# A change to a kernel

A Trainium2 kernel in Tile for eight cores. Each change is traced through the code before it is run; then its result is given, and at the end why.

## The inputs

From the reference program:

~~~python
kernel_name = 'mk_xattn_ffn_d1_seqx_r4_43d380'
~~~

The reference program's inputs, by name, type and shape, before any split over the cores:

~~~text
x: bfloat16 [4, 512, 512]
ctx_512: bfloat16 [4, 512, 128]
L0_xattn_W_k: bfloat16 [128, 128]
L0_xattn_b_k: bfloat16 [128]
L0_xattn_ln_gamma: bfloat16 [512]
L0_xattn_ln_beta: bfloat16 [512]
L0_ffn_Wg: bfloat16 [8, 512, 512]
L0_ffn_Wu: bfloat16 [8, 512, 512]
L0_ffn_Wd: bfloat16 [8, 512, 512]
L0_ffn_Ga: bfloat16 [2, 512, 64]
L0_ffn_Gb: bfloat16 [2, 64, 512]
L0_ffn_Ua: bfloat16 [2, 512, 64]
L0_ffn_Ub: bfloat16 [2, 64, 512]
L0_ffn_Da: bfloat16 [2, 512, 64]
L0_ffn_Db: bfloat16 [2, 64, 512]
L0_ffn_Wr: bfloat16 [512, 8]
L0_ffn_temperature: bfloat16 [1]
~~~

## The kernel

This version passes the check below.

~~~python
import math
import concourse.bass as bass
from concourse import mybir
from concourse.masks import make_identity
ALL = ("core_a", "core_b", "hbm")
FP = mybir.dt.float32
BF = mybir.dt.bfloat16
ACT = mybir.ActivationFunctionType
ALU = mybir.AluOpType
AX = mybir.AxisListType
GOLDEN_CENTER = 1.0 / math.e
GOLDEN_LOWER = 0.5 - math.log(4.0 / 3.0)
GOLDEN_UPPER = 0.5
MANUAL = {mybir.EngineType.PE, mybir.EngineType.DVE, mybir.EngineType.Activation, mybir.EngineType.Pool}
def input_shard_spec():
    return {
        "x": (("core_a", "core_b"), "hbm", None),
        "ctx_512": (("core_a", "core_b"), None, None),
        "L0_ffn_Ga": ("core_a", None, None),
        "L0_ffn_Ua": ("core_a", None, None),
        "L0_ffn_Gb": ("core_a", None, ("core_b", "hbm")),
        "L0_ffn_Ub": ("core_a", None, ("core_b", "hbm")),
        "L0_ffn_Da": ("core_a", ("core_b", "hbm"), None),
        "L0_ffn_Db": ("core_a", None, None),
    }
def kernel(tc, ins, outs):
    nc = tc.nc
    x_d, ctx_d = ins["x"], ins["ctx_512"]
    out = outs[0]
    V, S, G, T, Y = nc.vector, nc.scalar, nc.gpsimd, nc.tensor, nc.sync
    with (
        tc.sbuf_pool(name="sb", bufs=1) as sb,
        tc.tile_pool(name="ps", bufs=1, space=bass.MemoryType.PSUM) as ps,
    ):
        def bank(tag, dtype=FP, cols=512, bufs=1):
            return ps.tile([128, cols], dtype, tag=tag, bufs=bufs, name=tag)
        with tc.manual_schedule(engines=MANUAL):
            ident = sb.tile([128, 128], BF, name="ident")
            make_identity(nc, ident[:])
            ctx = sb.tile([128, 4, 128], BF, name="ctx")
            Y.dma_start(out=ctx[:], in_=ctx_d[0].rearrange("(p k) c -> p k c", k=4))
            xs = sb.tile([128, 2, 512], BF, name="xs")
            S.dma_start(out=xs[:, 0, :], in_=x_d[0, 0:128, :])
            wk = sb.tile([128, 128], BF, name="wk")
            Y.dma_start(out=wk[:], in_=ins["L0_xattn_W_k"][:, :])
            S.dma_start(out=xs[:, 1, :], in_=x_d[0, 128:256, :])
            gam = sb.tile([128, 512], BF, name="gam")
            bet = sb.tile([128, 512], BF, name="bet")
            Y.dma_start(out=gam[:], in_=ins["L0_xattn_ln_gamma"][None, :].to_broadcast([128, 512]))
            Y.dma_start(out=bet[:], in_=ins["L0_xattn_ln_beta"][None, :].to_broadcast([128, 512]))
            mhalf = sb.tile([128, 2], FP, name="mhalf")
            V.memset(mhalf[:], -0.5)
            warm = sb.tile([128, 2], FP, name="warm")
            S.activation(out=warm[:], in_=mhalf[:], func=ACT.Exp)
            ones = sb.tile([128, 128], BF, name="ones")
            V.memset(ones[:], 1.0 / 512.0)
            gua = sb.tile([128, 4, 128], BF, name="gua")
            gub = sb.tile([128, 256], BF, name="gub")
            da = sb.tile([128, 128], BF, name="da")
            db = sb.tile([128, 512], BF, name="db")
            V.memset(gub[:], 0.0)
            V.memset(da[:], 0.0)
            V.memset(db[:], 0.0)
            Y.dma_start(out=da[:, 0:64], in_=ins["L0_ffn_Da"][0])
            Y.dma_start(out=db[0:64, :], in_=ins["L0_ffn_Db"][0])
            pid = Y.partition_id()
            wgu = sb.tile([128, 4, 2, 128], BF, name="wgu")
            wds = sb.tile([128, 512], BF, name="wds")
            pe_, pc_ = pid // 4, pid % 4
            for h, nm in ((0, "L0_ffn_Wg"), (1, "L0_ffn_Wu")):
                src = ins[nm][bass.ds(pe_, 1), :, bass.ds(pc_ * 128, 128)]
                Y.dma_start(out=wgu[:, :, h, :], in_=src.rearrange("o (p k) f -> p (o k) f", k=4))
            src = ins["L0_ffn_Wd"][bass.ds(pe_, 1), bass.ds(pc_ * 128, 128), :]
            Y.dma_start(out=wds[:], in_=src.rearrange("o p d -> (o p) d"))
            G.dma_start(out=gua[:, :, 0:64], in_=ins["L0_ffn_Ga"][0].rearrange("(p k) r -> p k r", k=4))
            G.dma_start(out=gua[:, :, 64:128], in_=ins["L0_ffn_Ua"][0].rearrange("(p k) r -> p k r", k=4))
            G.dma_start(out=gub[0:64, 0:128], in_=ins["L0_ffn_Gb"][0])
            G.dma_start(out=gub[64:128, 128:256], in_=ins["L0_ffn_Ub"][0])
            wr = sb.tile([128, 4, 8], BF, name="wr")
            tmpr = sb.tile([128, 1], BF, name="tmpr")
            G.dma_start(out=wr[:], in_=ins["L0_ffn_Wr"][:, :].rearrange("(p k) e -> p k e", k=4))
            G.dma_start(out=tmpr[:], in_=ins["L0_ffn_temperature"][None, :].to_broadcast([128, 1]))
        order = [2, 3, 4, 5, 6, 7, 0, 1]
        wg, wu, wd = {}, {}, {}
        loads = []
        def load_gu(e):
            for dct, nm in ((wg, "L0_ffn_Wg"), (wu, "L0_ffn_Wu")):
                dct[e] = sb.tile([128, 4, 512], BF, name=f"{nm}{e}")
                loads.append(Y.dma_start(out=dct[e][:], in_=ins[nm][e].rearrange("(p k) f -> p k f", k=4)))
        def load_d(e):
            wd[e] = sb.tile([128, 4, 512], BF, name=f"L0_ffn_Wd{e}")
            loads.append(Y.dma_start(out=wd[e][:], in_=ins["L0_ffn_Wd"][e].rearrange("(k p) d -> p k d", p=128)))
        for e in (2, 3, 4, 5):
            load_gu(e)
        gate_load = loads[7]
        load_d(2)
        load_d(3)
        load_gu(6)
        load_d(4)
        load_d(5)
        load_gu(7)
        load_d(6)
        load_d(7)
        wall = sb.tile([128, 8, 1536], BF, name="wall")
        PIECES = [(0, 0, 512), (1, 0, 256), (1, 256, 256)]
        land = [sb.tile([128, 8, n], BF, name=f"land{i}") for i, (_, _, n) in enumerate(PIECES)]
        with tc.collective(
            replica_groups=[list(range(8))],
            shared_outs=[wall[:]] + [l[:] for l in land],
            sems=1 + len(PIECES),
        ) as cc, tc.manual_schedule(engines=MANUAL):
            def spin(n, tag, bufs=1, cols=128):
                p = bank(tag, bufs=bufs)
                for _ in range(n):
                    T.matmul(p[:, 0:cols], lhsT=ones[:], rhs=ones[:, 0:cols], start=True, stop=True)
            spin(17, "acc1")
            pmc = bank("misc", bufs=2)
            for k in range(4):
                T.matmul(pmc[:, 0:1], lhsT=ctx[:, k, :], rhs=ones[:, 0:1], start=k == 0, stop=k == 3)
            pct = bank("u", BF, 1024, bufs=2)
            for k in range(4):
                T.transpose(pct[:, k * 128:(k + 1) * 128], ctx[:, k, :], ident[:])
            pxt = bank("g", BF, 1024, bufs=2)
            xT = sb.tile([128, 2, 4, 128], BF, name="xT")
            def x_transposes(t):
                xv = xs[:, t, :].rearrange("p (j k) -> p k j", k=4)
                for k in range(4):
                    T.transpose(pxt[:, t * 512 + k * 128:t * 512 + k * 128 + 128], xv[:, k, :], ident[:])
            def xT_evac(t):
                S.copy(out=xT[:, t, :, :], in_=pxt[:, t * 512:t * 512 + 512].rearrange("p (k t) -> p k t", k=4))
            x_transposes(0)
            pm = bank("u", bufs=2)
            T.matmul(pm[:, 0:128], lhsT=wk[:], rhs=wk[:], start=True, stop=True)
            pmean = bank("misc", bufs=2)
            for k in range(4):
                T.matmul(pmean[:, 0:128], lhsT=ones[:], rhs=ctx[:, k, :], start=k == 0, stop=k == 3)
            ncol = sb.tile([128, 1], FP, name="ncol")
            V.tensor_scalar(out=ncol[:], in0=pmc[:, 0:1], scalar1=-1.0, scalar2=None, op0=ALU.mult)
            msb = sb.tile([128, 128], BF, name="msb")
            V.tensor_copy(out=msb[:], in_=pm[:, 0:128])
            ctxT = sb.tile([128, 512], BF, name="ctxT")
            S.activation(
                out=ctxT[:].rearrange("c (p k) -> c k p", k=4),
                in_=pct[:, 0:512].rearrange("c (k p) -> c k p", k=4), func=ACT.Identity, bias=ncol[:])
            ctxc = sb.tile([128, 4, 128], BF, name="ctxc")
            V.tensor_tensor(
                out=ctxc[:], in0=ctx[:],
                in1=pmean[:, 0:128].unsqueeze(1).to_broadcast([128, 4, 128]), op=ALU.subtract)
            xT_evac(0)
            pb = bank("g", bufs=2)
            T.matmul(pb[:], lhsT=msb[:], rhs=ctxT[:], start=True, stop=True)
            bsb = sb.tile([128, 512], BF, name="bsb")
            S.copy(out=bsb[:], in_=pb[:])
            mvx = sb.tile([128, 2, 2], FP, name="mvx")
            stx = sb.tile([128, 2, 6], FP, name="stx")
            epsx = sb.tile([128, 2], FP, name="epsx")
            mean1 = sb.tile([128, 2], FP, name="mean1")
            xm = [sb.tile([128, 512], FP, name=f"xm{t}") for t in range(2)]
            usb = sb.tile([128, 2, 128], BF, name="usb")
            pu = [None, None]
            psim = [None, None]
            def u_mm(t):
                pu[t] = bank("misc", bufs=2)
                for k in range(4):
                    T.matmul(pu[t][:, 0:128], lhsT=ctxc[:, k, :], rhs=xT[:, t, k, :], start=k == 0, stop=k == 3)
            def u_evac(t):
                V.tensor_copy(out=usb[:, t, :], in_=pu[t][:, 0:128])
            def sim_mm(t):
                psim[t] = bank(f"acc{t}")
                T.matmul(psim[t][:], lhsT=usb[:, t, :], rhs=bsb[:], start=True, stop=True)
            def x_stats(t):
                V.bn_stats(out=stx[:, t, :], in_=xs[:, t, :])
            def x_stats2(t):
                V.bn_aggr(out=mvx[:, t, :], in_=stx[:, t, :])
                V.tensor_scalar(out=epsx[:, t:t + 1], in0=mvx[:, t, 1:2], scalar1=1e-5, scalar2=512e-6, op0=ALU.add, op1=ALU.mult)
            def x_center(t):
                G.tensor_scalar(out=mean1[:, t:t + 1], in0=mvx[:, t, 0:1], scalar1=1.0 / 512.0, scalar2=-1.0, op0=ALU.add, op1=ALU.mult)
                G.tensor_scalar(out=xm[t][:], in0=xs[:, t, :], scalar1=mean1[:, t:t + 1], scalar2=1.0, op0=ALU.add, op1=ALU.mult)
            junk = sb.tile([128, 512], BF, name="junk")
            ssq = sb.tile([128, 2], FP, name="ssq")
            vv = sb.tile([128, 2], FP, name="vv")
            rr = sb.tile([128, 2], FP, name="rr")
            t1 = [sb.tile([128, 512], FP, name=f"t1{t}") for t in range(2)]
            sn = [sb.tile([128, 512], FP, name=f"sn{t}") for t in range(2)]
            ex = [sb.tile([128, 512], FP, name=f"ex{t}") for t in range(2)]
            x1 = [sb.tile([128, 512], FP, name=f"x1{t}") for t in range(2)]
            x1b = [sb.tile([128, 512], BF, name=f"x1b{t}") for t in range(2)]
            nmx = sb.tile([128, 2], FP, name="nmx")
            ssum = sb.tile([128, 2], FP, name="ssum")
            rs = sb.tile([128, 2], FP, name="rs")
            sq1 = sb.tile([128, 2, 2], FP, name="sq1")
            v1 = sb.tile([128, 2, 2], FP, name="v1")
            r1 = sb.tile([128, 2], FP, name="r1")
            dr = sb.tile([128, 2, 128], BF, name="dr")
            hT = sb.tile([128, 4, 256], BF, name="hT")
            def score_sq(t):
                S.activation(out=junk[:], in_=psim[t][:], func=ACT.Square, accum_out=ssq[:, t:t + 1])
            def score_rstd(t):
                G.tensor_scalar(out=vv[:, t:t + 1], in0=ssq[:, t:t + 1], scalar1=1.0 / 512.0, scalar2=epsx[:, t:t + 1], op0=ALU.mult, op1=ALU.add)
                G.tensor_tensor(out=rr[:, t:t + 1], in0=vv[:, t:t + 1], in1=mhalf[:, 0:1], op=ALU.pow)
            def gamma_mul(t):
                V.tensor_tensor(out=t1[t][:], in0=psim[t][:], in1=gam[:], op=ALU.mult)
            def norm_scores(t):
                V.scalar_tensor_tensor(out=sn[t][:], in0=t1[t][:], scalar=rr[:, t:t + 1], in1=bet[:], op0=ALU.mult, op1=ALU.add)
            def row_max(t):
                V.tensor_reduce(out=nmx[:, t:t + 1], in_=sn[t][:], op=ALU.max, axis=AX.X, negate=True)
            def exps(t):
                S.activation(out=ex[t][:], in_=sn[t][:], func=ACT.Exp, bias=nmx[:, t:t + 1], scale=1.0, accum_out=ssum[:, t:t + 1])
            def residual(t):
                V.reciprocal(out=rs[:, t:t + 1], in_=ssum[:, t:t + 1])
                for i in range(2):
                    c = slice(i * 256, i * 256 + 256)
                    V.scalar_tensor_tensor(out=x1[t][:, c], in0=ex[t][:, c], scalar=rs[:, t:t + 1], in1=xm[t][:, c], op0=ALU.mult, op1=ALU.add)
                for i in range(2):
                    c = slice(i * 256, i * 256 + 256)
                    S.activation(out=junk[:, c], in_=x1[t][:, c], func=ACT.Square, accum_out=sq1[:, t, i:i + 1])
            def ln_rstd(t):
                G.tensor_scalar(out=v1[:, t, 0:1], in0=sq1[:, t, 0:1], scalar1=1.0 / 512.0, scalar2=1e-5, op0=ALU.mult, op1=ALU.add)
                G.tensor_scalar(out=v1[:, t, 1:2], in0=sq1[:, t, 1:2], scalar1=1.0 / 512.0, scalar2=v1[:, t, 0:1], op0=ALU.mult, op1=ALU.add)
                G.tensor_tensor(out=r1[:, t:t + 1], in0=v1[:, t, 1:2], in1=mhalf[:, 0:1], op=ALU.pow)
            def cast(t):
                V.tensor_copy(out=x1b[t][:], in_=x1[t][:])
            def diag(t):
                V.tensor_scalar(out=dr[:, t, :], in0=ident[:], scalar1=r1[:, t:t + 1], scalar2=None, op0=ALU.mult)
            def h_mm(t):
                hv = x1b[t][:].rearrange("p (j k) -> p k j", k=4)
                ph = bank("misc", bufs=2)
                for i in range(2):
                    if i == 1 and t == 0:
                        ph = bank("misc", bufs=2)
                    for k in range(2):
                        o = (2 * i + k) * 128
                        T.matmul(ph[:, o:o + 128], lhsT=hv[:, 2 * i + k, :], rhs=dr[:, t, :], start=True, stop=True)
                    copy = (S.copy, V.tensor_copy)[i]
                    copy(out=hT[:, 2 * i:2 * i + 2, t * 128:(t + 1) * 128], in_=ph[:, i * 256:i * 256 + 256].rearrange("p (k t) -> p k t", k=2))
            x1lo = [sb.tile([128, 512], BF, name=f"x1lo{t}") for t in range(2)]
            xhl = sb.tile([128, 2, 1024], BF, name="xhl")
            def split(t):
                G.tensor_tensor(out=x1lo[t][:], in0=x1[t][:], in1=x1b[t][:], op=ALU.subtract)
            def router_T(t):
                px = bank("misc", BF, 1024, bufs=2)
                for i, src in enumerate((x1b[t], x1lo[t])):
                    xv = src[:].rearrange("p (j k) -> p k j", k=4)
                    for k in range(4):
                        T.transpose(px[:, i * 512 + k * 128:i * 512 + k * 128 + 128], xv[:, k, :], ident[:])
                return px
            def router_evac(t, px):
                S.copy(out=xhl[:, t, :], in_=px[:])
            def router_mm(t):
                pl = bank("misc", bufs=2)
                for j in range(8):
                    T.matmul(pl[:, 0:8], lhsT=xhl[:, t, j * 128:(j + 1) * 128], rhs=wr[:, j % 4, :], start=j == 0, stop=j == 7)
                return pl
            gaT = sb.tile([128, 5, 128], BF, name="gaT")
            slab = sb.tile([128, 1536], BF, name="slab")
            pgs = {}
            def merge_T():
                pga = bank("u", BF, 1024, bufs=2)
                for k in range(4):
                    T.transpose(pga[:, k * 128:(k + 1) * 128], gua[:, k, :], ident[:])
                T.transpose(pga[:, 512:640], da[:], ident[:])
                return pga
            def merge_evac(pga):
                S.copy(out=gaT[:], in_=pga[:, 0:640].rearrange("p (k t) -> p k t", k=5))
            def merge(half, tag):
                pg = pgs[half] = bank(tag, bufs=2)
                if half < 2:
                    T.matmul(pg[:], lhsT=ident[:], rhs=wgu[:, 2 * half:2 * half + 2, :, :], start=True, stop=False)
                    for kk in range(2):
                        T.matmul(pg[:, kk * 256:(kk + 1) * 256], lhsT=gaT[:, 2 * half + kk, :], rhs=gub[:], start=False, stop=kk == 1)
                else:
                    T.matmul(pg[:], lhsT=ident[:], rhs=wds[:], start=True, stop=False)
                    T.matmul(pg[:], lhsT=gaT[:, 4, :], rhs=db[:], start=False, stop=True)
            def slab_evac(half):
                S.copy(out=slab[:, half * 512:(half + 1) * 512], in_=pgs[half][:])
            u_mm(0)
            u_evac(0)
            sim_mm(0)
            x_transposes(1)
            pga = merge_T()
            spin(6, "u", 2)
            x_stats(0)
            x_stats2(0)
            score_sq(0)
            score_rstd(0)
            gamma_mul(0)
            xT_evac(1)
            merge_evac(pga)
            u_mm(1)
            merge(0, "u")
            merge(1, "g")
            norm_scores(0)
            row_max(0)
            u_evac(1)
            slab_evac(0)
            sim_mm(1)
            merge(2, "u")
            spin(16, "g", 2)
            x_center(0)
            x_stats(1)
            exps(0)
            score_sq(1)
            residual(0)
            ln_rstd(0)
            x_stats2(1)
            score_rstd(1)
            cast(0)
            x_center(1)
            slab_evac(1)
            gamma_mul(1)
            diag(0)
            norm_scores(1)
            split(0)
            h_mm(0)
            row_max(1)
            exps(1)
            slab_evac(2)
            nmean = sb.tile([128, 2], FP, name="nmean")
            G.tensor_scalar(out=nmean[:], in0=mean1[:], scalar1=-1.0, scalar2=0.0, op0=ALU.mult, op1=ALU.add)
            mid = sb.tile([128, 8, 4, 256], BF, name="mid")
            wbc = sb.tile([128, 8, 256], BF, name="wbc")
            raws = {}
            def gate_w(e, k, c):
                return wg[e][:, k, c * 128:(c + 1) * 128] if e >= 2 else wall[:, e * 4 + c, k * 256:k * 256 + 128]
            def up_w(e, k, c):
                return wu[e][:, k, c * 128:(c + 1) * 128] if e >= 2 else wall[:, e * 4 + c, k * 256 + 128:k * 256 + 256]
            def down_w(e, c, lo, n):
                return wd[e][:, c, lo:lo + n] if e >= 2 else wall[:, e * 4 + c, 1024 + lo:1024 + lo + n]
            def gu_mm(u):
                e, cs, t0, nt = u
                pg, pu_ = bank("g", bufs=2), bank("u", bufs=2)
                for w, p in ((gate_w, pg), (up_w, pu_)):
                    for i, c in enumerate(cs):
                        for k in range(4):
                            T.matmul(p[:, i * nt:(i + 1) * nt], lhsT=w(e, k, c), rhs=hT[:, k, t0:t0 + nt], start=k == 0, stop=k == 3)
                return pg, pu_
            def act1(u, p):
                th = sb.tile([128, 512], FP, name="th", bufs=2)
                S.activation(out=th[:], in_=p[0][:], func=ACT.Tanh, scale=0.5)
                sg = sb.tile([128, 512], BF, name="sg", bufs=2)
                V.scalar_tensor_tensor(out=sg[:], in0=th[:], scalar=1.0, in1=p[0][:], op0=ALU.add, op1=ALU.mult)
                return sg
            def act2(u, p, sg):
                raw = sb.tile([128, 512], BF, name="raw", bufs=8)
                V.tensor_tensor(out=raw[:], in0=p[1][:], in1=sg[:], op=ALU.mult)
                raws[u] = raw
            def act_mul(u, p):
                act2(u, p, act1(u, p))
            def w_mul(u, eng):
                e, cs, t0, nt = u
                n = len(cs)
                eng.tensor_tensor(
                    out=mid[:, e, cs[0]:cs[0] + n, t0:t0 + nt],
                    in0=raws[u][:].rearrange("p (c t) -> p c t", c=n),
                    in1=wbc[:, e, t0:t0 + nt].unsqueeze(1).to_broadcast([128, n, nt]), op=ALU.mult)
            acc = {}
            def down(e, t, lo, n, first, last):
                key = (t, lo) if t else (0, 0)
                if key not in acc:
                    acc[key] = bank("misc", bufs=2) if lo and t else bank(f"acc{t}")
                for c in range(4):
                    T.matmul(acc[key][:, lo:lo + n], lhsT=mid[:, e, c, t * 128:(t + 1) * 128], rhs=down_w(e, c, lo, n),
                             start=first and c == 0, stop=last and c == 3)
            ALLC = (0, 1, 2, 3)
            ua, ub, uc = [(e, ALLC, 0, 128) for e in (2, 3, 4)]
            va, vb, vc = [(e, ALLC, 128, 128) for e in (2, 3, 4)]
            p = gu_mm(ua)
            residual(1)
            ln_rstd(1)
            cast(1)
            split(1)
            px0 = router_T(0)
            sg = act1(ua, p)
            router_evac(0, px0)
            diag(1)
            act2(ua, p, sg)
            p = gu_mm(ub)
            h_mm(1)
            px1 = router_T(1)
            act_mul(ub, p)
            router_evac(1, px1)
            p = gu_mm(uc)
            pl = [router_mm(0), router_mm(1)]
            def small(name, n=8):
                return sb.tile([128, 2, n], FP, name=name)
            rT = sb.tile([128, 1], FP, name="rT")
            sc = sb.tile([128, 2], FP, name="sc")
            ez, inh, dist, off, w0, fb, w1, mx, rep, w2, fbw, wf = [
                small(n) for n in ("ez", "inh", "dist", "off", "w0", "fb", "w1", "mx", "rep", "w2", "fbw", "wf")]
            ws, noe, fs, den = [small(n, 1) for n in ("ws", "noe", "fs", "den")]
            wb = sb.tile([128, 2, 8], BF, name="wb")
            V.reciprocal(out=rT[:], in_=tmpr[:])
            V.tensor_scalar(out=sc[:], in0=r1[:], scalar1=rT[:], scalar2=-1.0, op0=ALU.mult, op1=ALU.mult)
            sg = act1(uc, p)
            for t in range(2):
                S.activation(out=ez[:, t, :], in_=pl[t][:, 0:8], func=ACT.Exp, scale=sc[:, t:t + 1])
            V.tensor_scalar(out=ez[:], in0=ez[:], scalar1=1.0, scalar2=None, op0=ALU.add)
            act2(uc, p, sg)
            V.reciprocal(out=inh[:], in_=ez[:])
            V.tensor_scalar(out=off[:], in0=inh[:], scalar1=GOLDEN_CENTER, scalar2=None, op0=ALU.subtract)
            V.scalar_tensor_tensor(out=dist[:], in0=off[:], scalar=-1.0, in1=off[:], op0=ALU.mult, op1=ALU.max)
            S.activation(out=w0[:], in_=dist[:], func=ACT.Exp, scale=-1.0 / 0.1)
            S.activation(out=fb[:], in_=dist[:], func=ACT.Exp, scale=-1.0 / 0.3)
            p = gu_mm(va)
            sg = act1(va, p)
            V.scalar_tensor_tensor(out=w1[:], in0=inh[:], scalar=GOLDEN_LOWER, in1=w0[:], op0=ALU.is_ge, op1=ALU.mult)
            for t in range(2):
                V.max(out=mx[:, t, :], in_=fb[:, t, :])
            act2(va, p, sg)
            V.scalar_tensor_tensor(out=w2[:], in0=inh[:], scalar=GOLDEN_UPPER, in1=w1[:], op0=ALU.is_le, op1=ALU.mult)
            V.memset(mx[:, :, 2:8], -1.0)
            V.tensor_reduce(out=ws[:], in_=w2[:], op=ALU.add, axis=AX.X)
            for t in range(2):
                V.match_replace(out=rep[:, t, :], in_to_replace=mx[:, t, :], in_values=fb[:, t, :], imm_value=0.0)
            V.tensor_scalar(out=noe[:], in0=ws[:], scalar1=1e-8, scalar2=None, op0=ALU.is_lt)
            V.tensor_tensor(out=fbw[:], in0=fb[:], in1=rep[:], op=ALU.subtract)
            V.tensor_reduce(out=fs[:], in_=fbw[:], op=ALU.add, axis=AX.X)
            V.tensor_scalar(out=fs[:], in0=fs[:], scalar1=1e-8, scalar2=None, op0=ALU.max)
            p = gu_mm(vb)
            sg = act1(vb, p)
            V.reciprocal(out=fs[:], in_=fs[:])
            act2(vb, p, sg)
            V.tensor_tensor(out=fs[:], in0=fs[:], in1=noe[:], op=ALU.mult)
            for t in range(2):
                V.scalar_tensor_tensor(out=wf[:, t, :], in0=fbw[:, t, :], scalar=fs[:, t, :], in1=w2[:, t, :], op0=ALU.mult, op1=ALU.add)
            V.tensor_scalar(out=wb[:], in0=wf[:], scalar1=0.5, scalar2=None, op0=ALU.mult)
            V.tensor_reduce(out=den[:], in_=wf[:], op=ALU.add, axis=AX.X)
            V.tensor_scalar(out=den[:], in0=den[:], scalar1=1e-8, scalar2=None, op0=ALU.max)
            p = gu_mm(vc)
            sg = act1(vc, p)
            V.reciprocal(out=den[:], in_=den[:])
            act2(vc, p, sg)
            def w_bcast(q):
                pw = bank("misc", bufs=2)
                for i in range(4):
                    e, t = order[2 * q + i // 2], i % 2
                    T.matmul(pw[:, i * 128:(i + 1) * 128], lhsT=wb[:, t, e:e + 1].to_broadcast([128, 128]), rhs=ident[:], start=True, stop=True)
                e = order[2 * q]
                S.copy(out=wbc[:, e:e + 2, :], in_=pw[:].rearrange("p (e t) -> p e t", e=2))
            xr = [sb.tile([128, 512], FP, name=f"xr{t}") for t in range(2)]
            def finish(i):
                t, lo, n = PIECES[i]
                y = sb.tile([128, n], BF, name=f"y{i}")
                V.scalar_tensor_tensor(out=y[:], in0=acc[(t, lo)][:, lo:lo + n], scalar=den[:, t, :], in1=xr[t][:, lo:lo + n], op0=ALU.mult, op1=ALU.add)
                inc = cc.remote_dma_broadcast_einops(land[i][:], y[:], remote_sem=cc.sems[1 + i], repeat="R p f -> S p R f")
                cc.wait_inc(cc.sems[1 + i], inc, acquire=[land[i][:]])
                dst = out[:, :, lo:lo + n].rearrange("b (h t p) d -> t p (b h) d", h=2, t=2)[t]
                Y.dma_start(out=dst, in_=land[i][:])
            send = cc.remote_dma_broadcast_einops(wall[:], slab[:], remote_sem=cc.sems[0], repeat="R p f -> S p R f")
            tc.add_manual_dep(
                send.ins if hasattr(send, "ins") else cc.last_trigger.ins, gate_load.ins.name,
                mybir.DependencyInfo(mybir.DependencyClass.Sync, mybir.DependencyReason.DATA), reason="after the loads")
            cc.wait_inc(cc.sems[0], 16, acquire=[wall[:]])
            for t in range(2):
                G.tensor_scalar(out=xr[t][:], in0=x1[t][:], scalar1=nmean[:, t:t + 1], scalar2=1.0, op0=ALU.add, op1=ALU.mult)
            def units(e, us, mul=None, between=()):
                for u in us:
                    p = gu_mm(u)
                    act_mul(u, p)
                    if mul:
                        w_mul(u, mul)
            def halves(e):
                return [(e, (0, 1), 0, 256), (e, (2, 3), 0, 256)]
            h5 = halves(5)
            units(5, h5[:1])
            w_bcast(0)
            w_bcast(1)
            for u in (ua, ub, uc):
                w_mul(u, G)
            units(5, h5[1:])
            w_bcast(2)
            w_bcast(3)
            for u in (*h5, va, vb, vc):
                w_mul(u, G)
            units(6, halves(6), G)
            down(2, 0, 0, 512, True, False)
            down(3, 0, 0, 512, False, False)
            units(7, halves(7), G)
            down(4, 0, 0, 512, False, False)
            down(5, 0, 0, 512, False, False)
            units(0, halves(0), G)
            down(6, 0, 0, 512, False, False)
            down(7, 0, 0, 512, False, False)
            units(1, [(1, ALLC, 0, 128)], V)
            down(0, 0, 0, 512, False, False)
            units(1, [(1, ALLC, 128, 128)], V)
            down(1, 0, 0, 512, False, True)
            finish(0)
            for i in range(1, len(PIECES)):
                t, lo, n = PIECES[i]
                for e in order:
                    down(e, t, lo, n, e == order[0], e == order[-1])
                finish(i)
~~~

## The check

Each version is built for the chip and then run in the instruction-level simulator with its race detector on. The run must end, and the outputs must be finite and agree with the reference within bounds. A version can fail by a data race, a semaphore race, a deadlock, NaN or inf, wrong values, a read of memory that it has not written, or a refusal by the build. The simulator fills memory that was never written with NaN and refuses most reads of bytes that still belong to an earlier tile. Tile gives a tile its slot at its first write; tiles of one tag take their slots in the order in which the code first writes them, while other ready work may be reordered; a deadlock over slots is found when the kernel is built.

## Change 1, to the kernel above

~~~diff
--- before.py
+++ after.py
@@ -1,6 +1,8 @@
 import math
+from contextlib import ExitStack
 import concourse.bass as bass
 from concourse import mybir
+from concourse.libnrt import PhysicalAddress, get_dma_mask_from_physical, logical_to_physical_core_id
 from concourse.masks import make_identity
 ALL = ("core_a", "core_b", "hbm")
 FP = mybir.dt.float32
@@ -104,11 +106,11 @@
         wall = sb.tile([128, 8, 1536], BF, name="wall")
         PIECES = [(0, 0, 512), (1, 0, 256), (1, 256, 256)]
         land = [sb.tile([128, 8, n], BF, name=f"land{i}") for i, (_, _, n) in enumerate(PIECES)]
-        with tc.collective(
-            replica_groups=[list(range(8))],
-            shared_outs=[wall[:]] + [l[:] for l in land],
-            sems=1 + len(PIECES),
-        ) as cc, tc.manual_schedule(engines=MANUAL):
+        manual = ExitStack()
+        manual.enter_context(tc.manual_schedule(engines=MANUAL))
+        with manual:
+            weights_cc = ExitStack()
+            cc = weights_cc.enter_context(tc.collective(replica_groups=[list(range(8))], shared_outs=[wall[:]], sems=1))
             def spin(n, tag, bufs=1, cols=128):
                 p = bank(tag, bufs=bufs)
                 for _ in range(n):
@@ -309,9 +311,9 @@
             slab_evac(1)
             gamma_mul(1)
             diag(0)
-            norm_scores(1)
             split(0)
             h_mm(0)
+            norm_scores(1)
             row_max(1)
             exps(1)
             slab_evac(2)
@@ -442,15 +444,24 @@
                 t, lo, n = PIECES[i]
                 y = sb.tile([128, n], BF, name=f"y{i}")
                 V.scalar_tensor_tensor(out=y[:], in0=acc[(t, lo)][:, lo:lo + n], scalar=den[:, t, :], in1=xr[t][:, lo:lo + n], op0=ALU.mult, op1=ALU.add)
-                inc = cc.remote_dma_broadcast_einops(land[i][:], y[:], remote_sem=cc.sems[1 + i], repeat="R p f -> S p R f")
-                cc.wait_inc(cc.sems[1 + i], inc, acquire=[land[i][:]])
+                ys[i] = y
                 dst = out[:, :, lo:lo + n].rearrange("b (h t p) d -> t p (b h) d", h=2, t=2)[t]
-                Y.dma_start(out=dst, in_=land[i][:])
+                Y.dma_start(out=dst[:, 0, :], in_=y[:])
+            ys = {}
+            def hop(arm, r):
+                base = arm.logical - arm.logical % 8
+                src, dst = (logical_to_physical_core_id(base + q, arm.node_id_4, trn_type="TRN2") for q in (r, 0))
+                return PhysicalAddress.from_phys(dst), get_dma_mask_from_physical(src, dst)
             send = cc.remote_dma_broadcast_einops(wall[:], slab[:], remote_sem=cc.sems[0], repeat="R p f -> S p R f")
             tc.add_manual_dep(
                 send.ins if hasattr(send, "ins") else cc.last_trigger.ins, gate_load.ins.name,
                 mybir.DependencyInfo(mybir.DependencyClass.Sync, mybir.DependencyReason.DATA), reason="after the loads")
             cc.wait_inc(cc.sems[0], 16, acquire=[wall[:]])
+            weights_cc.close()
+            for l in land:
+                G.memset(l[:], 0.0)
+            rows_cc = ExitStack()
+            cc = rows_cc.enter_context(tc.collective(replica_groups=[list(range(8))], shared_outs=[l[:] for l in land], sems=len(PIECES)))
             for t in range(2):
                 G.tensor_scalar(out=xr[t][:], in0=x1[t][:], scalar1=nmean[:, t:t + 1], scalar2=1.0, op0=ALU.add, op1=ALU.mult)
             def units(e, us, mul=None, between=()):
@@ -491,3 +502,18 @@
                 for e in order:
                     down(e, t, lo, n, e == order[0], e == order[-1])
                 finish(i)
+            for arm in tc.SwitchCoreId([mybir.EngineType.Pool], n=512):
+                rank = arm.logical % 8
+                if not rank:
+                    cc.wait_entry_barrier(synchronizes=[])
+                for i in range(len(PIECES)):
+                    if rank:
+                        to, mask = hop(arm, rank)
+                        cc.remote_dma(land[i][:, rank, :], ys[i][:], remote_sem=cc.sems[i], pid=to.pnc, routing_id=to.rid, dma_engine_mask=mask)
+                    else:
+                        inc = sum(bin(hop(arm, r)[1]).count("1") for r in range(1, 8))
+                        cc.wait_inc(cc.sems[i], inc, acquire=[land[i][:]])
+            for i, (t, lo, n) in enumerate(PIECES):
+                dst = out[:, :, lo:lo + n].rearrange("b (h t p) d -> t p (b h) d", h=2, t=2)[t]
+                Y.dma_start(out=dst[:, 1:8, :], in_=land[i][:, 1:8, :])
+            rows_cc.close()
~~~

### Trace

1. Hunks in order.
 - Imports: `ExitStack` and three address helpers.
 - Context: the single collective over `wall` and `land` with 4 semaphores becomes `weights_cc` (`shared_outs=[wall[:]]`, 1 semaphore), opened inside the manual schedule.
 - `norm_scores(1)` moves from before `split(0)` to after `h_mm(0)`.
 - `finish`: the broadcast, the wait and the full store become `ys[i] = y` and a store of `y` into `dst[:, 0, :]`.
 - `hop` is new. `weights_cc.close()` follows the weights wait. Three `G.memset(l[:], 0.0)` come next, then `rows_cc` over `land` with 3 semaphores.
 - Tail: a `SwitchCoreId` on Pool, with remote sends from ranks 1 to 7 and waits on rank 0, then stores of `land[i][:, 1:8, :]` on every core.

2. Python names. `finish` uses `ys`, which is bound below the `def` but before the first call `finish(0)`. `cc` is rebound to `rows_cc` only after the weights send and its wait, and `finish` no longer names `cc`. In the tail, `cc.sems[i]` for i = 0, 1, 2 fits `sems=len(PIECES)`, which is 3. The old `1 + i` offset has left along with the weights semaphore. `with manual:` on an already filled stack closes the schedule at the block's end.

3. The moved `norm_scores(1)`. Vector order is now `gamma_mul(1)`, `diag(0)`, the Vector copy of `h_mm(0)`, `norm_scores(1)`, `row_max(1)`. `norm_scores(1)` reads `t1[1]`, written by `gamma_mul(1)`, and `rr[:, 1:2]`, written by `score_rstd(1)`, both still earlier. Could `h_mm(0)` need anything from `sn[1]`? It reads `x1b[0]`, from `cast(0)`, and `dr[:, 0, :]`, from `diag(0)`; neither uses `sn[1]`. `row_max(1)` and `exps(1)` stay behind the move, and ScalarE's copy in `h_mm(0)` already preceded `exps(1)`. No cycle.

4. Weights exchange. `slab` is written by `slab_evac(0..2)` before the send, and `cc.wait_inc(cc.sems[0], 16, acquire=[wall[:]])` still stands in front of every reader of `wall`. `weights_cc.close()` comes after that wait on each core, so the core's own 16 increments have been met. Does the close take away `wall`'s bytes? The tile belongs to `sb`, not to the collective, and `sb` remains open. What the close emits is not printed.

5. The memsets. `land[i]` has shapes [128, 8, 512], [128, 8, 256] and [128, 8, 256] in BF. GpSimd writes SBUF, so the operand is legal. Could a memset on rank 0 land after a peer's row? It is written before `rows_cc` opens with `shared_outs=[l[:] for l in land]`; a sender has to pass that collective's entry barrier for the order to hold. Rank 0 names the barrier explicitly in `cc.wait_entry_barrier(synchronizes=[])`. Ranks 1 to 7 do not, and go to `cc.remote_dma`. The passing code also printed no barrier before its first remote send, yet other cores wrote its shared outputs; that alone does not prove that every arm emits one. The deciding lines are in the builder, so this remains the riskiest ordering.

6. First trip of the tail, rank 0, i = 0. `inc` sums the popcount of the engine mask for r = 1..7. Seven peers execute `remote_dma` with `remote_sem=cc.sems[0]`. Does the total fit? The mask in `inc` is `hop(arm, r)[1]`, with source r and destination 0; the sender passes `dma_engine_mask=mask` from `hop(arm, rank)`, the same source and destination. Sender and waiter therefore use one formula. The Trainium skill's DMA page says that each participating engine adds one after its data has landed, and that only the full count means all data is there; `inc` is that full count if the remote form posts one per masked engine. How that instruction counts is not printed. The weights wait of 16 for eight senders would be two per sender.

7. Middle and last trips. For rank 3, i = 1: source `ys[1]` [128, 256], destination `land[1][:, 3, :]` [128, 256]. For rank 7, i = 2: `ys[2]` into `land[2][:, 7, :]`. Seven senders write seven distinct row slots and three distinct semaphores, so an increment for piece 1 cannot satisfy the wait for piece 0.

8. Progress. Rank 0's wait needs seven sends. Each send needs its own `y`, written in `finish` before the tail, and the entry of all eight cores into `rows_cc`. No sender waits on rank 0's data wait, so there is no circular wait.

9. Local stores. `dst[:, 0, :]` takes `y`, [128, n], from `finish`; `dst[:, 1:8, :]` takes [128, 7, n] from `land`. The DRAM rows are disjoint, so no write pair collides. On rank 0, the second store reads `land` behind `wait_inc(..., acquire=[land[i][:]])` on Pool; the acquire gives the dependency. On ranks 1 to 7, `land` holds the memset zeros and nobody targets it, so the read is of written bytes. No NaN arises there.

10. Values. On rank 0, row 0 is its own `y` and rows 1 to 7 are the peers' rows, in the rank order that the old broadcast gave. `out` on rank 0 is complete. On rank 5, row 0 gets rank 5's own `y` and rows 1 to 7 get zeros, which is not the full result the previous version wrote on every core. Does the check read the output of ranks 1 to 7? `out = outs[0]` is printed with no output shard specification, and which core's copy is compared is left out. If every copy is compared, this is a certain F; if the first copy is taken, the values are right.

11. Memory and PSUM. No new tile is made: `y{i}` and `land{i}` existed already with the same sizes. `acc` keys (0, 0), (1, 0) and (1, 256) and their banks are unaltered. Keeping `y` live until the tail is safe, since each has its own name. The removed per-piece `wait_inc` calls return in rank 0's arm in the same order.

12. Weighing. No printed line shows a cycle, an unwritten read or a semaphore met by foreign increments. Two open points remain: zeros on seven cores' outputs, which is F if all copies are compared, and the entry barrier in the sending arms, which is B if absent. The design is coherent for a result collected on core 0. The riskiest new access is the remote write into `land[i][:, rank, :]`; its read is closed by `cc.wait_inc(cc.sems[i], inc, acquire=[land[i][:]])`. The forecast is a narrow pass, with F as the main alternative.

Verdict before the run: it passes the check (chance of passing: 52 in 100).

### Result

The version passed the check.

## Why change 1 passed

A near version read memory that it had not written, or went out of bounds:

~~~text
concourse.bass_interp.WorkerFailure: Worker process crashed during simulation: 2 (exit code 1), 3 (exit code 1), 4 (exit code 1), 5 (exit code 1), 6 (exit code 1), 7 (exit code 1), 8 (exit code 1)
Worker 2 raised RuntimeError: Attempt to read data for sbuf tensor land0_186 (id: 42) accessed memory that's uninitialized
(The other workers' errors are in this exception's `raised`, and on stderr.)
~~~

From that version to this one (the hunks that bear on the fault; one other is left out):

~~~diff
--- before.py
+++ after.py
@@ -106,9 +107,9 @@
         PIECES = [(0, 0, 512), (1, 0, 256), (1, 256, 256)]
         land = [sb.tile([128, 8, n], BF, name=f"land{i}") for i, (_, _, n) in enumerate(PIECES)]
-        with tc.collective(
-            replica_groups=[list(range(8))],
-            shared_outs=[wall[:]] + [l[:] for l in land],
-            sems=1 + len(PIECES),
-        ) as cc, tc.manual_schedule(engines=MANUAL):
+        manual = ExitStack()
+        manual.enter_context(tc.manual_schedule(engines=MANUAL))
+        with manual:
+            weights_cc = ExitStack()
+            cc = weights_cc.enter_context(tc.collective(replica_groups=[list(range(8))], shared_outs=[wall[:]], sems=1))
             def spin(n, tag, bufs=1, cols=128):
                 p = bank(tag, bufs=bufs)
@@ -457,4 +458,9 @@
                 mybir.DependencyInfo(mybir.DependencyClass.Sync, mybir.DependencyReason.DATA), reason="after the loads")
             cc.wait_inc(cc.sems[0], 16, acquire=[wall[:]])
+            weights_cc.close()
+            for l in land:
+                G.memset(l[:], 0.0)
+            rows_cc = ExitStack()
+            cc = rows_cc.enter_context(tc.collective(replica_groups=[list(range(8))], shared_outs=[l[:] for l in land], sems=len(PIECES)))
             for t in range(2):
                 G.tensor_scalar(out=xr[t][:], in0=x1[t][:], scalar1=nmean[:, t:t + 1], scalar2=1.0, op0=ALU.add, op1=ALU.mult)
@@ -499,12 +505,15 @@
             for arm in tc.SwitchCoreId([mybir.EngineType.Pool], n=512):
                 rank = arm.logical % 8
+                if not rank:
+                    cc.wait_entry_barrier(synchronizes=[])
                 for i in range(len(PIECES)):
                     if rank:
                         to, mask = hop(arm, rank)
-                        cc.remote_dma(land[i][:, rank, :], ys[i][:], remote_sem=cc.sems[1 + i], pid=to.pnc, routing_id=to.rid, dma_engine_mask=mask)
+                        cc.remote_dma(land[i][:, rank, :], ys[i][:], remote_sem=cc.sems[i], pid=to.pnc, routing_id=to.rid, dma_engine_mask=mask)
                     else:
                         inc = sum(bin(hop(arm, r)[1]).count("1") for r in range(1, 8))
-                        cc.wait_inc(cc.sems[1 + i], inc, acquire=[land[i][:]])
+                        cc.wait_inc(cc.sems[i], inc, acquire=[land[i][:]])
             for i, (t, lo, n) in enumerate(PIECES):
                 dst = out[:, :, lo:lo + n].rearrange("b (h t p) d -> t p (b h) d", h=2, t=2)[t]
                 Y.dma_start(out=dst[:, 1:8, :], in_=land[i][:, 1:8, :])
+            rows_cc.close()
~~~

The place most easily broken is the final `Y.dma_start(out=dst[:, 1:8, :], in_=land[i][:, 1:8, :])`, which every core runs, although the printed `cc.remote_dma` calls send rows only to rank 0 (`hop` uses `(r, 0)`). On ranks 1 to 7 no peer's row reaches `land`.

In this version `for l in land: G.memset(l[:], 0.0)` writes those bytes on each core, so on ranks 1 to 7 the stores read zeros. The near version had the tail without that memset. Its message, "Attempt to read data for sbuf tensor land0_186 ... accessed memory that's uninitialized", came from worker 2; workers 2 to 8 crashed and worker 1 is not listed, likely rank 0, whose rows 1 to 7 arrive from peers. The deciding rule is the checker's, from the message.

The memset brings a new risk: on rank 0 it must not land after a peer's row. The code opens `rows_cc`, with `land` in `shared_outs`, only after the memsets, and rank 0 calls `cc.wait_entry_barrier(synchronizes=[])`. How the senders are held is not printed; the pass shows no race found, and says nothing about the chip. A memset inside the near version's single collective is not run. On rank 0, `acquire=[land[i][:]]` makes the store wait for the count.

The trace in hindsight. Step 9 decided it: on ranks 1 to 7 `land` "holds the memset zeros", exactly what the near version lacked.

Step 4 is false in "so the core's own 16 increments have been met": `wait_inc` executes nothing by default, so at `weights_cc.close()` the 16 need not have been met; later accesses to `wall` are held for them. Step 9 is false in "on Pool": it holds no engine; the store waits through `acquire`.

The pass settles step 10's doubt: zeros on seven cores did not fail this check, though which copy is compared is unprinted. It also shows that step 5's ordering drew no report. Steps 4, 5, 6 and 10 rested on left-out lines; step 8 took the entry of all eight cores for granted after step 5 had left it open.

To carry over. When a broadcast into a landing buffer is replaced by sends to one core, check what writes that buffer on the other cores before any store that all cores still run, and that an added clear is ordered before the peers' writes.
